# Layer-1 attention: paired key-block order, first-pass units spread over the items of a group, and score, exponential and PSUM hand-offs carried across head groups

A Trainium2 kernel in raw Bass, reviewed for correctness before it was run.

## The reference

~~~python
import numpy as np
import jax
import jax.numpy as jnp
def _softmax(x, axis=-1):
    return jax.nn.softmax(x, axis=axis)
def _gelu(x):
    return jax.nn.gelu(x, approximate=True)
def _silu(x):
    return jax.nn.silu(x)
def _sigmoid(x):
    return jax.nn.sigmoid(x)
def _layernorm(x, axis=-1, eps=1e-05):
    m = jnp.mean(x, axis=axis, keepdims=True)
    v = jnp.var(x, axis=axis, keepdims=True)
    return (x - m) / jnp.sqrt(v + eps)
def _scatter_add(tgt, idx, src, axis=0):
    return tgt.at[idx].add(src)
def _segment_sum(src, seg, n):
    return jax.ops.segment_sum(src, seg, n)
kernel_name = 'mk_prb_d2_jaxref_r8_f3d73e'
def setup_inputs(seed: int=0):
    np.random.seed(seed)
    _w = jnp.asarray
    def _L0_attn_setup():
        import jax, jax.numpy as jnp
        import numpy as np
        B, T, DM = (2, 512, 256)
        H, HKV, HD, CHUNK = (16, 4, 128, 128)
        N_REP = H // HKV
        def _chunked_attention(q, k, v):
            b, h, tq, d = q.shape
            tk = k.shape[2]
            n_chunks = tk // CHUNK
            scale = 1.0 / np.sqrt(d).astype(np.float32)
            k_chunks = k.reshape(b, h, n_chunks, CHUNK, d).transpose(2, 0, 1, 3, 4)
            v_chunks = v.reshape(b, h, n_chunks, CHUNK, d).transpose(2, 0, 1, 3, 4)
            starts = (jnp.arange(n_chunks) * CHUNK).astype(jnp.int32)
            q_pos = jnp.arange(tq)[:, None]
            def step(carry, xs):
                m, s, o = carry
                kc, vc, st = xs
                scores = scale * jnp.einsum('bhqd,bhkd->bhqk', q, kc)
                k_pos = st + jnp.arange(CHUNK)[None, :]
                mask = k_pos > q_pos
                scores = jnp.where(mask[None, None], -jnp.inf, scores)
                chunk_max = scores.max(axis=-1)
                new_max = jnp.maximum(m, chunk_max)
                exp_new = jnp.exp(scores - new_max[..., None])
                chunk_sum = exp_new.sum(axis=-1)
                scale_prev = jnp.exp(m - new_max)
                new_sum = scale_prev * s + chunk_sum
                new_out = scale_prev[..., None] * o + jnp.einsum('bhqk,bhkd->bhqd', exp_new, vc)
                return ((new_max, new_sum, new_out), None)
            init = (jnp.full((b, h, tq), -jnp.inf, jnp.float32), jnp.zeros((b, h, tq), jnp.float32), jnp.zeros((b, h, tq, d), jnp.float32))
            (m, s, o), _ = jax.lax.scan(step, init, (k_chunks, v_chunks, starts))
            return o / s[..., None]
        key = jax.random.key(seed)
        ks = jax.random.split(key, 5)
        s = 0.02
        return {'x': jax.random.normal(ks[0], (B, T, DM), jnp.float32), 'wq': jax.random.normal(ks[1], (DM, H * HD), jnp.float32) * s, 'wk': jax.random.normal(ks[2], (DM, HKV * HD), jnp.float32) * s, 'wv': jax.random.normal(ks[3], (DM, HKV * HD), jnp.float32) * s, 'wo': jax.random.normal(ks[4], (H * HD, DM), jnp.float32) * s}
    _L0_attn_in = _L0_attn_setup()
    def _L0_ffn_setup():
        import jax, jax.numpy as jnp
        import numpy as np
        HIDDEN = 256
        INTER = 688
        LUT_SIZE = 16
        def _ghost_linear(x, idx, lut):
            w = lut[idx]
            return jnp.einsum('bsh,oh->bso', x, w)
        key = jax.random.key(seed)
        k_x, k_lut, k_g, k_u, k_d = jax.random.split(key, 5)
        x = jax.random.normal(k_x, (2, 512, HIDDEN), dtype=jnp.float32)
        lut = jax.random.normal(k_lut, (LUT_SIZE,), dtype=jnp.float32) * 0.02
        gate_idx = jax.random.randint(k_g, (INTER, HIDDEN), 0, LUT_SIZE, dtype=jnp.int32)
        up_idx = jax.random.randint(k_u, (INTER, HIDDEN), 0, LUT_SIZE, dtype=jnp.int32)
        down_idx = jax.random.randint(k_d, (HIDDEN, INTER), 0, LUT_SIZE, dtype=jnp.int32)
        return {'x': x, 'lut': lut, 'gate_idx': gate_idx, 'up_idx': up_idx, 'down_idx': down_idx}
    _L0_ffn_in = _L0_ffn_setup()
    def _L1_attn_setup():
        import jax, jax.numpy as jnp
        import numpy as np
        D_MODEL = 256
        NUM_HEADS = 16
        D_HEAD = D_MODEL // NUM_HEADS
        key = jax.random.key(seed)
        kx, kq, kk, kv, ko = jax.random.split(key, 5)
        std = np.sqrt(2.0 / (D_MODEL + D_MODEL)).astype(np.float32)
        def tn(k):
            return std * jax.random.truncated_normal(k, -3.0, 3.0, (D_MODEL, D_MODEL), dtype=jnp.float32)
        return {'x': jax.random.normal(kx, (4, 256, D_MODEL), dtype=jnp.float32), 'w_q': tn(kq), 'w_k': tn(kk), 'w_v': tn(kv), 'w_o': tn(ko)}
    _L1_attn_in = _L1_attn_setup()
    def _L1_ffn_setup():
        import jax, jax.numpy as jnp
        import numpy as np
        B, S, H, I, E, NS, TOPK = (2, 128, 256, 176, 8, 1, 2)
        SCALE = 1.0
        key = jax.random.key(seed)
        ks = jax.random.split(key, 8)
        init = lambda k, shp: jax.random.normal(k, shp, dtype=jnp.float32) * 0.02
        return dict(x=jax.random.normal(ks[0], (B, S, H), dtype=jnp.float32), router_w=init(ks[1], (E, H)), shared_gate=init(ks[2], (I, H)), shared_up=init(ks[3], (I, H)), shared_down=init(ks[4], (H, I)), w_gate=init(ks[5], (E, I, H)), w_up=init(ks[6], (E, I, H)), w_down=init(ks[7], (E, H, I)))
    _L1_ffn_in = _L1_ffn_setup()
    _d = {'L0_attn_x': _L0_attn_in['x'], 'L0_attn_wq': _L0_attn_in['wq'], 'L0_attn_wk': _L0_attn_in['wk'], 'L0_attn_wv': _L0_attn_in['wv'], 'L0_attn_wo': _L0_attn_in['wo'], 'L0_ffn_lut': _L0_ffn_in['lut'], 'L0_ffn_gate_idx': _L0_ffn_in['gate_idx'], 'L0_ffn_up_idx': _L0_ffn_in['up_idx'], 'L0_ffn_down_idx': _L0_ffn_in['down_idx'], 'L1_attn_w_q': _L1_attn_in['w_q'], 'L1_attn_w_k': _L1_attn_in['w_k'], 'L1_attn_w_v': _L1_attn_in['w_v'], 'L1_attn_w_o': _L1_attn_in['w_o'], 'L1_ffn_router_w': _L1_ffn_in['router_w'], 'L1_ffn_shared_gate': _L1_ffn_in['shared_gate'], 'L1_ffn_shared_up': _L1_ffn_in['shared_up'], 'L1_ffn_shared_down': _L1_ffn_in['shared_down'], 'L1_ffn_w_gate': _L1_ffn_in['w_gate'], 'L1_ffn_w_up': _L1_ffn_in['w_up'], 'L1_ffn_w_down': _L1_ffn_in['w_down']}
    _x0 = _d['L0_attn_x']
    _d['L0_attn_x'] = jax.random.normal(jax.random.fold_in(jax.random.key(seed), 1), (1, 1024, 256), dtype=_x0.dtype)
    del _x0
    return _d
def reference(L0_attn_x, L0_attn_wq, L0_attn_wk, L0_attn_wv, L0_attn_wo, L0_ffn_lut, L0_ffn_gate_idx, L0_ffn_up_idx, L0_ffn_down_idx, L1_attn_w_q, L1_attn_w_k, L1_attn_w_v, L1_attn_w_o, L1_ffn_router_w, L1_ffn_shared_gate, L1_ffn_shared_up, L1_ffn_shared_down, L1_ffn_w_gate, L1_ffn_w_up, L1_ffn_w_down):
    def _L0_attn_ref(x, wq, wk, wv, wo):
        import jax, jax.numpy as jnp
        import numpy as np
        B, T, DM = (2, 512, 256)
        H, HKV, HD, CHUNK = (16, 4, 128, 128)
        N_REP = H // HKV
        def _chunked_attention(q, k, v):
            b, h, tq, d = q.shape
            tk = k.shape[2]
            n_chunks = tk // CHUNK
            scale = 1.0 / np.sqrt(d).astype(np.float32)
            k_chunks = k.reshape(b, h, n_chunks, CHUNK, d).transpose(2, 0, 1, 3, 4)
            v_chunks = v.reshape(b, h, n_chunks, CHUNK, d).transpose(2, 0, 1, 3, 4)
            starts = (jnp.arange(n_chunks) * CHUNK).astype(jnp.int32)
            q_pos = jnp.arange(tq)[:, None]
            def step(carry, xs):
                m, s, o = carry
                kc, vc, st = xs
                scores = scale * jnp.einsum('bhqd,bhkd->bhqk', q, kc)
                k_pos = st + jnp.arange(CHUNK)[None, :]
                mask = k_pos > q_pos
                scores = jnp.where(mask[None, None], -jnp.inf, scores)
                chunk_max = scores.max(axis=-1)
                new_max = jnp.maximum(m, chunk_max)
                exp_new = jnp.exp(scores - new_max[..., None])
                chunk_sum = exp_new.sum(axis=-1)
                scale_prev = jnp.exp(m - new_max)
                new_sum = scale_prev * s + chunk_sum
                new_out = scale_prev[..., None] * o + jnp.einsum('bhqk,bhkd->bhqd', exp_new, vc)
                return ((new_max, new_sum, new_out), None)
            init = (jnp.full((b, h, tq), -jnp.inf, jnp.float32), jnp.zeros((b, h, tq), jnp.float32), jnp.zeros((b, h, tq, d), jnp.float32))
            (m, s, o), _ = jax.lax.scan(step, init, (k_chunks, v_chunks, starts))
            return o / s[..., None]
        b, t, _ = x.shape
        q = (x @ wq).reshape(b, t, H, HD)
        k = (x @ wk).reshape(b, t, HKV, HD)
        v = (x @ wv).reshape(b, t, HKV, HD)
        k = jnp.repeat(k, N_REP, axis=2)
        v = jnp.repeat(v, N_REP, axis=2)
        q = q.transpose(0, 2, 1, 3)
        k = k.transpose(0, 2, 1, 3)
        v = v.transpose(0, 2, 1, 3)
        out = _chunked_attention(q, k, v)
        out = out.transpose(0, 2, 1, 3).reshape(b, t, H * HD)
        return out @ wo
    def _L0_ffn_ref(x, lut, gate_idx, up_idx, down_idx):
        import jax, jax.numpy as jnp
        import numpy as np
        HIDDEN = 256
        INTER = 688
        LUT_SIZE = 16
        def _ghost_linear(x, idx, lut):
            w = lut[idx]
            return jnp.einsum('bsh,oh->bso', x, w)
        gate = _ghost_linear(x, gate_idx, lut)
        up = _ghost_linear(x, up_idx, lut)
        h = jax.nn.silu(gate) * up
        return _ghost_linear(h, down_idx, lut)
    def _L1_attn_ref(x, w_q, w_k, w_v, w_o):
        import jax, jax.numpy as jnp
        import numpy as np
        D_MODEL = 256
        NUM_HEADS = 16
        D_HEAD = D_MODEL // NUM_HEADS
        b, s, _ = x.shape
        def split_heads(t):
            return t.reshape(b, s, NUM_HEADS, D_HEAD).transpose(0, 2, 1, 3)
        q = split_heads(x @ w_q)
        k = split_heads(x @ w_k)
        v = split_heads(x @ w_v)
        scale = 1.0 / np.sqrt(D_HEAD).astype(np.float32)
        scores = jnp.einsum('bhqd,bhkd->bhqk', q, k) * scale
        causal = jnp.tril(jnp.ones((s, s), dtype=bool))
        scores = jnp.where(causal, scores, -jnp.inf)
        probs = jax.nn.softmax(scores, axis=-1)
        attn = jnp.einsum('bhqk,bhkd->bhqd', probs, v)
        attn = attn.transpose(0, 2, 1, 3).reshape(b, s, D_MODEL)
        return attn @ w_o
    def _L1_ffn_ref(x, router_w, shared_gate, shared_up, shared_down, w_gate, w_up, w_down):
        import jax, jax.numpy as jnp
        import numpy as np
        B, S, H, I, E, NS, TOPK = (2, 128, 256, 176, 8, 1, 2)
        SCALE = 1.0
        Bs, Ss, Hs = x.shape
        flat = x.reshape(-1, Hs)
        N = flat.shape[0]
        g = flat @ shared_gate.T
        u = flat @ shared_up.T
        shared_out = jax.nn.sigmoid(g) * u @ shared_down.T
        logits = flat @ router_w.T
        weights = jax.nn.softmax(logits, axis=-1)
        top_w, top_idx = jax.lax.top_k(weights, TOPK)
        top_w = top_w * SCALE
        comb = jnp.zeros_like(weights).at[jnp.arange(N)[:, None], top_idx].add(top_w)
        xb = flat.astype(jnp.bfloat16)
        wg = w_gate.astype(jnp.bfloat16)
        wu = w_up.astype(jnp.bfloat16)
        wd = w_down.astype(jnp.bfloat16)
        ge = jnp.einsum('nh,eih->nei', xb, wg)
        ue = jnp.einsum('nh,eih->nei', xb, wu)
        he = jax.nn.sigmoid(ge) * ue
        de = jnp.einsum('nei,ehi->neh', he, wd)
        routed = (comb.astype(jnp.bfloat16)[:, :, None] * de).astype(jnp.float32).sum(axis=1)
        return x + shared_out.reshape(Bs, Ss, Hs) + routed.reshape(Bs, Ss, Hs)
    x = L0_attn_x
    xn = _layernorm(x, axis=-1)
    x = x + _L0_attn_ref(xn, L0_attn_wq, L0_attn_wk, L0_attn_wv, L0_attn_wo) + _L0_ffn_ref(xn, L0_ffn_lut, L0_ffn_gate_idx, L0_ffn_up_idx, L0_ffn_down_idx)
    xn = _layernorm(x, axis=-1)
    x = x + _L1_attn_ref(xn, L1_attn_w_q, L1_attn_w_k, L1_attn_w_v, L1_attn_w_o) + _L1_ffn_ref(xn, L1_ffn_router_w, L1_ffn_shared_gate, L1_ffn_shared_up, L1_ffn_shared_down, L1_ffn_w_gate, L1_ffn_w_up, L1_ffn_w_down)
    return x
_drawn_inputs = setup_inputs
def setup_inputs(seed=0):
    import zlib
    import numpy as np
    out = dict(_drawn_inputs(seed))
    spreads = {}
    factors = {'L0_attn_wq': 8.0,
     'L0_attn_wk': 8.0,
     'L1_ffn_router_w': 8.0,
     'L1_ffn_shared_gate': 47.91,
     'L1_ffn_w_gate': 8.0,
     'L1_ffn_w_up': 8.0,
     'L1_ffn_w_down': 8.0,
     'L1_ffn_shared_up': 3.432,
     'L1_ffn_shared_down': 3.432}
    for name, (base, spread) in spreads.items():
        noise = np.random.default_rng([zlib.crc32(name.encode()), seed]).standard_normal(out[name].shape)
        drawn = base * np.exp(spread * noise) if base else spread * noise
        out[name] = jnp.asarray(drawn.astype(out[name].dtype))
    for name, factor in factors.items():
        out[name] = (out[name] * factor).astype(out[name].dtype)
    return out
~~~

## The kernel before

This version passed the check below.

Parts that the change does not touch are left out, as marked.

~~~python
from contextlib import ExitStack
import concourse.bass as bass
from concourse import mybir
ALU = mybir.AluOpType
ACT = mybir.ActivationFunctionType
F32 = mybir.dt.float32
F32R = mybir.dt.float32r
BF16 = mybir.dt.bfloat16
I32 = mybir.dt.int32
U32 = mybir.dt.uint32
AX_X = mybir.AxisListType.X
P = 128
T = 1024
D = 256
TT = T // P
KT = D // P
BANK = 512
HALVES = T // BANK
EPS = 1e-5
HD0 = 128
G = 4
HG = 4
QKV = (HG + 2) * HD0
SCALE0 = float(HD0) ** -0.5
BLOCKS = TT * (TT + 1) // 2
ENTRIES = BLOCKS + TT
# ... lines 27 to 29 left out
LUT = 16
WCOLS = IT0 * P * KT
PIECE = 3 * WCOLS // G
# ... lines 33 to 36 left out
TERMS = ("HH", "HM", "MH", "HL", "LH", "MM")
SPLIT = 3
KS = len(TERMS) * HD1
ITEMS = HG * TT
E = 8
INTER1 = 176
REST1 = INTER1 - P
XT = E + E // 2
REST_AT = P // 2
BIG = 3.0e38
def causal_width(i):
    return (i + 1) * P
def key_chunks(i):
# ... lines 50 to 55 left out
SCORES = [(i, h) for i in range(TT) for h in range(0, HG, heads_at_once(i))]
SCORE_NO = {key: n for n, key in enumerate(SCORES)}
SLOTS = len(SCORES) + TT
PROJECT_AT = (23, 24, 24, 25, 26, 26, 27, 28, 28, 29, 29, 29)
LOOK_UPS = "001111111111111111111111222220"
O_AFTER = 2
# ... lines 62 to 86 left out
STEPS = attention_steps()
ENTRY_NO = {(s[1], s[2]): n for n, s in enumerate([s for s in STEPS if s[0] == "T"])}
BLOCK_NO = {(s[1], s[2]): n for n, s in enumerate([s for s in STEPS if s[0] == "V"])}
ENTRY_AT = {n: key for key, n in ENTRY_NO.items()}
FIRST_ENTRY = [ENTRY_AT[min(n for n, key in ENTRY_AT.items() if key[0] == u)] for u in range(TT)]
def is_block(key):
    return key[1] <= key[0]
def two_layers(nc, x, wqkv0, wo0, lut, idx0, w1, router, shared, wg1, wu1, wd1, pick, out):
    ctx = ExitStack()
    with ctx:
        def sem(name):
            return ctx.enter_context(nc.semaphore(name))
        SIZE = {F32: 4, F32R: 4, I32: 4, U32: 4, BF16: 2}
# ... lines 100 to 109 left out
        ps = ctx.enter_context(nc.psum_tensor("ps", [P, 8, BANK], F32))
        T_BANK, O_BANK, Y_BANK = 4, 6, 7
        keep = Region(-(-nc.sbuf_base // 32) * 32)
        acc = keep.tile("acc", [P, TT, D], F32)
        xn = keep.tile("xn", [P, TT, D], F32)
        xh = keep.tile("xh", [P, KT, T], F32R)
        xl = keep.tile("xl", [P, KT, T], F32R)
        ident = keep.tile("ident", [P, P], F32)
        identb = keep.tile("identb", [P, P], BF16)
        maskb = keep.tile("maskb", [P, P], BF16)
        maskt = keep.tile("maskt", [P, P], BF16)
        stats = keep.tile("stats", [P, TT, 6], F32)
        mv = keep.tile("mv", [P, TT, 2], F32)
        ln = keep.tile("ln", [P, 6, TT], F32)
        iota_i = keep.tile("iota_i", [P, TT, E], I32)
        lut_sb = keep.tile("lut_sb", [P, LUT], F32)
        nmin = keep.tile("nmin", [P, 2, HG], F32)
        ssum = keep.tile("ssum", [P, 2, HG], F32)
        rsum = keep.tile("rsum", [P, 2, HG], F32)
        looked = Region(keep.at)
        w0 = looked.tile("w0", [P, 3 * WCOLS], F32)
        parted = Region(keep.at)
        part_q = {c: parted.tile("part_q" + c, [P, KT, T], BF16) for c in "HML"}
        part_k = {c: parted.tile("part_k" + c, [P, KT, T], BF16) for c in "HML"}
        staged = Region(keep.at)
        w1_st = staged.tile("w1_st", [P, KT, 4 * D], F32)
        sh_st = staged.tile("sh_st", [P, 3, 2 * D], F32)
        rest_at = max(looked.at, parted.at, staged.at)
        ra = Region(rest_at)
        kh = ra.tile("kh", [P, T], F32R)
        kl = ra.tile("kl", [P, T], F32R)
        vh = ra.tile("vh", [P, TT, P], F32R)
        vl = ra.tile("vl", [P, TT, P], F32R)
        qh = ra.tile("qh", [P, HG, T], F32R)
        ql = ra.tile("ql", [P, HG, T], F32R)
        wq_st = ra.tile("wq_st", [P, KT, QKV], F32)
        wq_h = ra.tile("wq_h", [P, KT, QKV], F32R)
        wq_l = ra.tile("wq_l", [P, KT, QKV], F32R)
        wo_st = ra.tile("wo_st", [P, HG, D], F32)
        wo_h = ra.tile("wo_h", [P, HG, D], F32R)
        wo_l = ra.tile("wo_l", [P, HG, D], F32R)
        prob = ra.tile("prob", [P, 2, HG, T], F32)
        PT_RING = 3
        pth = ra.tile("pth", [P, PT_RING, BANK], F32R)
        ptl = ra.tile("ptl", [P, PT_RING, BANK], F32R)
        rbc = ra.tile("rbc", [P, BANK], F32)
        on = ra.tile("on", [P, BANK], F32)
        oh = ra.tile("oh", [P, 2, BANK], F32R)
        ol = ra.tile("ol", [P, 2, BANK], F32R)
        idx_st = ra.tile("idx_st", [P, PIECE], I32)
        idxb = ra.tile("idxb", [P, PIECE], BF16)
        hit = ra.tile("hit", [P, 2, PIECE // 2], BF16)
        rm = Region(rest_at)
        hid0h = rm.tile("hid0h", [P, IT0, BANK], F32R)
        hid0l = rm.tile("hid0l", [P, IT0, BANK], F32R)
        act0 = rm.tile("act0", [P, 2, BANK], F32)
        hid0 = rm.tile("hid0", [P, 2, BANK], F32)
        assert rm.at - rest_at >= 4 * T * SIZE[F32]
        w0h = rm.tile("w0h", [P, 3 * WCOLS], F32R)
        w0l = rm.tile("w0l", [P, 3 * WCOLS], F32R)
        rl = Region(rm.at)
        w1o_h = rl.tile("w1o_h", [P, KT, D], F32R)
        w1o_l = rl.tile("w1o_l", [P, KT, D], F32R)
        xg = rl.tile("xg", [P, KT, XT * P], BF16)
        xu = rl.tile("xu", [P, KT, XT * P], BF16)
        xd = rl.tile("xd", [P, XT, D], BF16)
        sel = rl.tile("sel", [E, XT * P], BF16)
        rt_st = rl.tile("rt_st", [P, KT, E], F32)
        rt_h = rl.tile("rt_h", [P, KT, E], F32R)
        rt_l = rl.tile("rt_l", [P, KT, E], F32R)
        hidden = Region(rl.at)
        w1_h = rl.tile("w1_h", [P, KT, 3 * D], F32R)
        w1_l = rl.tile("w1_l", [P, KT, 3 * D], F32R)
        xhid = hidden.tile("xhid", [P, XT, BANK], BF16)
# ... lines 184 to 186 left out
        qs = rs.tile("qs", [KS + SPLIT, H1, T], BF16)
        ks = rs.tile("ks", [KS + SPLIT, H1, T], BF16)
        assert rs.at <= rm.at
        xb = behind.tile("xb", [P, KT, T], BF16)
        rout = behind.tile("rout", [P, 8, TT * E], F32)
        top_i = behind.tile("top_i", [P, TT, E], U32)
        comb = behind.tile("comb", [P, TT, E], BF16)
        iota8 = behind.tile("iota8", [P, TT, E], F32)
        moe = Region(behind.at)
        sh_h = moe.tile("sh_h", [P, 3, 2 * D], F32R)
        sh_l = moe.tile("sh_l", [P, 3, 2 * D], F32R)
        hid1h = moe.tile("hid1h", [P, 2 * HALVES, BANK], F32R)
        hid1l = moe.tile("hid1l", [P, 2 * HALVES, BANK], F32R)
        routed = Region(moe.at)
        diff = Region(moe.at).tile("diff", [P, 2, BANK], F32)
        act1 = moe.tile("act1", [P, 2, BANK], F32)
        hid1 = moe.tile("hid1", [P, 2, BANK], F32)
        xact = routed.tile("xact", [P, 2, BANK], BF16)
        xraw = routed.tile("xraw", [P, 2, BANK], BF16)
        xw = routed.tile("xw", [P, 2, BANK], BF16)
        combt = routed.tile("combt", [E, T], BF16)
        a1 = Region(behind.at)
        PT1_RING = 4
        pt1 = a1.tile("pt1", [P, PT1_RING, T], F32)
        r1 = Region(keep.at)
        vg = r1.tile("vg", [P, TT, HG, 32], F32)
        att = r1.tile("att", [P, TT, D], F32)
        ot = r1.tile("ot", [P, T], F32)
        rows = r1.tile("rows", [SPLIT * HG, T], BF16)
        low = r1.tile("low", [P, 3, ITEMS], F32)
        lowb = r1.tile("lowb", [P, TT, SPLIT, HG], BF16)
        rden = r1.tile("rden", [P, TT, HG], F32)
# ... lines 219 to 246 left out
        s_ct, s_combt = sem("s_ct"), sem("s_combt")
        a_sc, a_min, a_low, a_t, a_row, a_dma = (sem("a_" + n) for n in ("sc", "min", "low", "t", "row", "dma"))
        b_s, b_e, b_v, b_o, b_t, b_att = (sem("b_" + n) for n in ("s", "e", "v", "o", "t", "att"))
        s_vz, s_vg, s_ones, s_scratch = sem("s_vz"), sem("s_vg"), sem("s_ones"), sem("s_scratch")
        s_at, s_ath, s_atl, f_y, f_add = (sem(n) for n in ("s_at", "s_ath", "s_atl", "f_y", "f_add"))
        block = ctx.enter_context(nc.Block())
        scratch = nc.dram_tensor("scratch", (2, SPLIT, D, T), BF16, kind="Internal").ap()
        STACK_DMAS = 2 * len(TERMS)
        PJ = 12
        CHUNKS = [("k", 0), ("k", 1)] + [("q", h, c) for c in range(2) for h in range(HG)] + [("v", 0), ("v", 1)]
        def steps(more):
            kept = [st for st in STEPS if more or st[0] != "P" or st[1] in (0, 2, 4, 6)]
            return [("W", st[1] // 2) if st[0] == "P" and not more else st for st in kept]
        def f32(ap):
            return ap.bitcast(F32)
        def half_cols(half):
            return slice(half * BANK, (half + 1) * BANK)
        def query_width(n):
            return (TT - n % TT) * P
        def low_rows():
            return ps[0:SPLIT * HG, A_BANK, :].bitcast(BF16)
        WIDE = next(i for i in range(TT) if causal_width(i) > BANK) * HG
        PER_HALF = [list(range(WIDE // HALVES * half, WIDE // HALVES * (half + 1)))
                    + list(range(WIDE + (ITEMS - WIDE) // HALVES * half, WIDE + (ITEMS - WIDE) // HALVES * (half + 1)))
                    for half in range(HALVES)]
        FIRST_PASS = [n for half in PER_HALF for n in half]
        BESIDE_HIDDEN = len(PER_HALF[0]) - (ITEMS - WIDE) // HALVES
        BESIDE_DOWN = (ITEMS - WIDE) // (TT // 2)
        def first_bank(k):
            return 6 + k % 2 if FIRST_PASS[k] < WIDE else 2 * (k % 2)
        def beside_hidden(half, it):
            at = half * len(PER_HALF[0])
            return range(at + BESIDE_HIDDEN * it // XT, at + BESIDE_HIDDEN * (it + 1) // XT)
        def beside_down(pair):
            at = (pair // 2 + 1) * BESIDE_HIDDEN + pair * BESIDE_DOWN
            return range(at, at + BESIDE_DOWN)
        O1_BANK, A_BANK = 4, 6
        def softmax_end(u):
            return SCORE_NO[(u, HG - heads_at_once(u))] + 1
        def unit_scores(i, h):
            s = 2 * (SCORE_NO[(i, h)] % 2)
            n = heads_at_once(i)
            return ps[:, s:s + 2, :].rearrange("p b n -> p (b n)")[:, 0:n * score_stride(i)].rearrange(
                "p (h k) -> p h k", h=n)[:, :, 0:causal_width(i)]
        def score_slot(h, w):
            return ps[:, 2 * (h % 2):2 * (h % 2) + 2, :].rearrange("p b n -> p (b n)")[:, 0:w]
        def pair_cols(t):
            return ps[:, 6 + t % 4 // 2, t % 2 * D:(t % 2 + 1) * D]
        def rows0(it):
            return P if it < IT0 - 1 else LAST0
        def rows1(it):
            return P if it == 0 else REST1
        CHUNKS1 = [(s, mt, half) for s in "qk" for mt in range(KT) for half in range(HALVES)] + [
            ("v", t, t + 1) for t in range(0, TT, 2)]
# ... lines 301 to 305 left out
        def _(sp):
# ... lines 307 to 323 left out
            sp.dma_start(sh_st[:], shared).then_inc(s_sh, 16)
            for side, (parts, stack) in enumerate(((part_q, qs), (part_k, ks))):
                for mt in range(KT):
                    sp.wait_ge(p1_parts, side * KT * HALVES + (mt + 1) * HALVES)
# ... lines 328 to 334 left out
            for g in range(G1):
                sp.wait_ge(a_row, g + 1)
                for n in range(SPLIT):
                    sp.dma_start(qs[KS + n:KS + n + 1, g * HG:(g + 1) * HG, :],
# ... lines 339 to 417 left out
        def _(act):
            def normalise(layer):
                act.wait_ge(s_var, layer + 1)
                act.activation(ln[:, 1, :], ln[:, 0, :], ACT.Sqrt).then_inc(s_sd, 1)
                for c in range(KT * HALVES):
                    act.wait_ge(s_xt, layer * KT * HALVES + c + 1)
                    cols = half_cols(c % HALVES)
                    act.activation(xh[:, c // HALVES, cols], ps[:, c, :], ACT.Copy).then_inc(s_xth, 1)
                    if layer == 1:
                        act.activation(xb[:, c // HALVES, cols], ps[:, c, :], ACT.Copy).then_inc(s_xb, 1)
            normalise(0)
            def projected(g, c):
# ... lines 430 to 442 left out
            def large_weights(n):
                cols = slice(n * WCOLS // 2, (n + 1) * WCOLS // 2)
                act.activation(w0h[:, cols], w0[:, cols], ACT.Copy).then_inc(w0_h, 1)
            def group(g, more):
                for st in steps(more):
                    if st[0] == "P":
                        projected(g + 1, st[1])
                    elif st[0] == "W":
                        act.wait_ge(ex, G * len(SCORES))
                        large_weights(st[1])
                    elif st[0] == "E":
                        _, i, h0 = st
                        act.wait_ge(nm, g * len(SCORES) + SCORE_NO[(i, h0)] + 1)
                        if i >= 2:
                            act.wait_ge(tr, g * ENTRIES + ENTRY_NO[(i - 2, i - 2)] + 1)
# ... lines 458 to 463 left out
                    elif st[0] == "T":
# ... lines 465 to 468 left out
                        if is_block(key):
                            b = BLOCK_NO[key]
                            if b >= PT_RING:
                                act.wait_ge(pvb, g * BLOCKS + b - PT_RING + 1)
                            act.activation(pth[:, b % PT_RING, :], src, ACT.Copy).then_inc(tr_h, 1)
                        else:
                            u = key[0]
                            if u >= 1:
                                act.wait_ge(onorm, g * TT + u)
                            act.activation(rbc[:], src, ACT.Copy).then_inc(tr_r, 1)
            for c in range(PJ):
                projected(0, c)
            with act.Fori(0, G - 1) as g:
                group(g, True)
            group(G - 1, False)
            act.wait_ge(s_piece, G * 4 * LUT)
            for n in range(4, 6):
                large_weights(n)
            def hidden_parts(n, ready, large, hidden_, r, signal, it):
                act.wait_ge(ready, n + 1)
                act.activation(large[0:r, it, :], hidden_[0:r, n % 2, :], ACT.Copy).then_inc(signal, 1)
            for n in range(HALVES * IT0):
                it, r = n % IT0, rows0(n % IT0)
# ... lines 492 to 498 left out
            for c, (side, a_, b_) in enumerate(CHUNKS1):
# ... lines 500 to 504 left out
                if side == "v":
                    act.wait_ge(s_res, 1)
                    ins = act.activation(v1[:, a_:a_ + 2, :], src, ACT.Copy)
                else:
                    parts, scale = (part_q, -SCALE1) if side == "q" else (part_k, 1.0)
                    ins = act.activation(parts["H"][:, a_, half_cols(b_)], src, ACT.Copy, scale=scale)
                ins.then_inc(p1_h, 1)
                if 1 <= c <= 2 * KT * HALVES:
                    side, mt, half = CHUNKS1[c - 1]
                    act.wait_ge(p1_diff, c)
                    act.activation((part_q if side == "q" else part_k)["M"][:, mt, half_cols(half)],
                                   diff[:, (c - 1) % 2, :], ACT.Copy).then_inc(p1_mid, 1)
            act.wait_ge(s_lgx, 1)
            act.activation(rout[:, 2, :], rout[:, 1, :], ACT.Exp).then_inc(s_e8, 1)
            act.wait_ge(p1_parts, 2 * KT * HALVES)
            for n in range(HALVES * 2):
# ... lines 521 to 524 left out
                    hidden_parts(n - 1, sh_hid, hid1h, hid1, rows1((n - 1) % 2), sh_hh, n - 1)
            hidden_parts(n, sh_hid, hid1h, hid1, rows1(1), sh_hh, n)
            act.wait_ge(s_ct, 1)
            act.activation(combt[:], comb_rows(), ACT.Copy).then_inc(s_combt, 1)
            for n in range(HALVES * XT):
                act.wait_ge(x_gu, n + 1)
                act.activation(xact[:, n % 2, :], ps[:, 2 * (n % 2), :], ACT.Sigmoid).then_inc(x_act, 1)
                act.wait_ge(x_wp, n + 1)
                if n >= 2:
                    act.wait_ge(x_hid, n - 1)
                act.activation(xw[:, n % 2, :], ps[:, 4 + n % 2, :], ACT.Copy).then_inc(x_w, 1)
            def values(g):
                act.activation(vg[:, :, :, 0:HD1],
                               v1[:, :, bass.ds(g * (HG * HD1), HG * HD1)].rearrange("p t (h d) -> p t h d", h=HG),
                               ACT.Copy).then_inc(s_vg, 1)
            def group1(g, more):
                for n in range(ITEMS):
                    w = query_width(n)
                    act.wait_ge(b_s, g * ITEMS + n + 1)
                    if n >= PT1_RING:
                        act.wait_ge(b_v, g * ITEMS + n - PT1_RING + 1)
                    act.activation(pt1[:, n % PT1_RING, 0:w], score_slot(n, w), ACT.Exp, scale=-1.0).then_inc(b_e, 1)
                act.wait_ge(b_v, (g + 1) * ITEMS)
                if more:
                    values(g + 1)
                for c in range(HALVES):
                    act.activation(ot[:, half_cols(c)], ps[:, O1_BANK + c, :], ACT.Copy).then_inc(b_o, 1)
            act.wait_ge(s_vz, 2)
            act.wait_ge(p1_h, len(CHUNKS1))
            values(0)
            with act.Fori(0, G1 - 1) as g:
                group1(g, True)
            group1(G1 - 1, False)
            for c in range(KT * HALVES):
                act.wait_ge(s_at, c + 1)
                act.activation(xh[:, c // HALVES, half_cols(c % HALVES)], ps[:, c, :], ACT.Copy).then_inc(s_ath, 1)
        @block.vector
        def _(dve):
            chain = [0]
            def link(ins):
                chain[0] += 1
                ins.then_inc(s_dve, 1)
                dve.wait_ge(s_dve, chain[0])
            def normalise(layer):
                for t in range(TT):
                    ins = dve.bn_stats(stats[:, t, :], acc[:, t, :])
# ... lines 571 to 584 left out
                for c in range(KT * HALVES):
                    dve.wait_ge(s_xth, layer * KT * HALVES + c + 1)
                    if layer == 1:
                        dve.wait_ge(s_xb, c + 1)
                    kt, cols = c // HALVES, half_cols(c % HALVES)
                    dve.tensor_tensor(xl[:, kt, cols], ps[:, c, :], f32(xh[:, kt, cols]),
                                      ALU.subtract).then_inc(s_xtl, 1)
# ... lines 592 to 628 left out
            def small_weights(n):
                dve.wait_ge(w0_h, n + 1)
                cols = slice(n * WCOLS // 2, (n + 1) * WCOLS // 2)
                dve.tensor_tensor(w0l[:, cols], w0[:, cols], f32(w0h[:, cols]), ALU.subtract).then_inc(w0_l, 1)
            def group(g, more):
                for st in steps(more):
                    if st[0] == "P":
# ... lines 636 to 638 left out
                    elif st[0] == "M":
                        _, i, h = st
                        n = heads_at_once(i)
                        dve.wait_ge(sc, g * len(SCORES) + SCORE_NO[(i, h)] + 1)
                        dve.tensor_reduce(nmin[:, i % 2, h:h + n], unit_scores(i, h), AX_X, ALU.min).then_inc(nm, 1)
                    elif st[0] == "L":
                        look_up(g, st[1])
                    elif st[0] == "T":
                        key = st[1:]
                        m = ENTRY_NO[key]
                        if key == FIRST_ENTRY[key[0]]:
                            u = key[0]
                            dve.wait_ge(ex, g * len(SCORES) + softmax_end(u))
                            dve.reciprocal(rsum[:, u % 2, :], ssum[:, u % 2, :]).then_inc(rc, 1)
                        if is_block(key):
# ... lines 654 to 746 left out
            dve.tensor_tensor(comb[:], by_expert(6), by_expert(3), ALU.mult).then_inc(s_comb, 1)
            def minima(g, n, bank, k):
                i = n // HG
                w = causal_width(i)
                dve.wait_ge(a_sc, g * ITEMS + k + 1)
                dve.tensor_reduce(low[:, 0, n:n + 1],
                                  ps[:, bank:bank + -(-w // BANK), :].rearrange("p b n -> p (b n)")[:, 0:w], AX_X,
# ... lines 754 to 771 left out
            for half in range(HALVES):
                for it in range(XT):
# ... lines 774 to 781 left out
                    for k in beside_hidden(half, it):
                        minima(0, FIRST_PASS[k], first_bank(k), k)
                weighted(n)
                for pair in range(2 * half, 2 * half + 2):
                    add_pair(pair, x_y, x_add)
                    for k in beside_down(pair):
                        minima(0, FIRST_PASS[k], first_bank(k), k)
            def minima_parts(g):
                base = g * (2 * SPLIT - 1)
                dve.wait_ge(a_min, (g + 1) * ITEMS)
                by = [low[:, m, :].rearrange("p (t h) -> p t h", t=TT) for m in range(3)]
                dve.tensor_scalar(lowb[:, :, 0, :], by[0], -1.0, None, ALU.mult).then_inc(a_low, 1)
                dve.wait_ge(a_low, base + 1)
                dve.scalar_tensor_tensor(out=by[1], in0=by[0], scalar=-1.0, in1=lowb[:, :, 0, :],
                                         op0=ALU.mult, op1=ALU.subtract).then_inc(a_low, 1)
                dve.wait_ge(a_low, base + 2)
                dve.tensor_copy(lowb[:, :, 1, :], by[1]).then_inc(a_low, 1)
                dve.wait_ge(a_low, base + 3)
                dve.tensor_tensor(by[2], by[1], lowb[:, :, 1, :], ALU.subtract).then_inc(a_low, 1)
                dve.wait_ge(a_low, base + 4)
                dve.tensor_copy(lowb[:, :, 2, :], by[2]).then_inc(a_low, 1)
            def minima_rows(g):
                dve.wait_ge(a_t, g + 1)
                dve.tensor_copy(rows[:], low_rows()).then_inc(a_row, 1)
            def outputs(g):
                dve.wait_ge(b_t, g + 1)
                o = ps[:, A_BANK:A_BANK + 2, :].rearrange("p b (t h d) -> p (b t) h d", t=4, h=HG)
                dve.reciprocal(rden[:], o[:, :, :, HD1]).then_inc(b_att, 1)
                dve.wait_ge(b_att, g * 3 + 1)
                for c in range(2):
                    t = slice(c * 4, c * 4 + 4)
                    r = rden[:, t, :].rearrange("p t (h a) -> p t h a", a=1).broadcast_to([P, 4, HG, HD1])
                    dst = att[:, t, bass.ds(g * (HG * HD1), HG * HD1)].rearrange("p t (h d) -> p t h d", h=HG)
                    dve.tensor_tensor(dst, o[:, t, :, 0:HD1], r, ALU.mult).then_inc(b_att, 1)
            minima_parts(0)
            minima_rows(0)
            with dve.Fori(0, G1 - 1) as g:
                for n in range(ITEMS):
                    minima(g + 1, n, A_BANK, n)
                minima_parts(g + 1)
                minima_rows(g + 1)
                outputs(g)
            outputs(G1 - 1)
            for c in range(KT * HALVES):
                dve.wait_ge(s_ath, c + 1)
                kt, cols = c // HALVES, half_cols(c % HALVES)
                dve.tensor_tensor(xl[:, kt, cols], ps[:, c, :], f32(xh[:, kt, cols]), ALU.subtract).then_inc(s_atl, 1)
            for t in range(TT):
                add_tile(f_y, t, t, 4 + t % 4, f_add)
        @block.tensor
        def _(pe):
            def mm(out_, l, r, first, last, **kw):
                return pe.matmul(out_, l, r, start=first, stop=last, skip_group_check=True, **kw)
            def mm3(o, lh, ll, rh, rl, first, last):
                mm(o, lh, rh, first, False)
                mm(o, lh, rl, False, False)
                return mm(o, ll, rh, False, last)
            def transpose_input(layer):
                for c in range(KT * HALVES):
# ... lines 841 to 848 left out
            def project(g, c):
# ... lines 850 to 855 left out
                if chunk[0] == "v":
                    first = True
                    for a in range(4):
                        tok = slice((chunk[1] * 4 + a) * P, (chunk[1] * 4 + a + 1) * P)
                        o = bank[:, a * P:(a + 1) * P]
                        w = slice((HG + 1) * P, (HG + 2) * P)
                        for kt in range(KT):
                            ins = mm(o, xh[:, kt, tok], wq_h[:, kt, w], first, False)
                            first = False
                            ins = mm(o, xh[:, kt, tok], wq_l[:, kt, w], False, False)
                            ins = mm(o, xl[:, kt, tok], wq_h[:, kt, w], False, a == 3 and kt == KT - 1)
                else:
                    half = chunk[-1]
                    head = HG if chunk[0] == "k" else chunk[1]
                    w = slice(head * P, (head + 1) * P)
                    tok = slice(half * BANK, (half + 1) * BANK)
                    for kt in range(KT):
                        mm(bank, wq_h[:, kt, w], xh[:, kt, tok], kt == 0, False)
                        mm(bank, wq_h[:, kt, w], xl[:, kt, tok], False, False)
                        ins = mm(bank, wq_l[:, kt, w], xh[:, kt, tok], False, kt == KT - 1)
                ins.then_inc(pj, 1)
            def group(g, more):
                for st in steps(more):
                    if st[0] == "P":
                        if st[1] == 0:
                            pe.wait_ge(ex, (g + 1) * len(SCORES))
                        project(g + 1, st[1])
                    elif st[0] == "S":
# ... lines 884 to 887 left out
                        if n >= 2:
                            pe.wait_ge(ex, g * len(SCORES) + n - 1)
                        tok = slice(i * P, (i + 1) * P)
                        scores_ = unit_scores(i, h)
# ... lines 892 to 902 left out
                    elif st[0] == "T":
# ... lines 904 to 913 left out
                        if is_block(key):
                            pe.wait_ge(ex, g * len(SCORES) + softmax_end(u))
                        else:
                            pe.wait_ge(rc, g * TT + u + 1)
# ... lines 918 to 925 left out
                    elif st[0] == "V":
# ... lines 927 to 934 left out
                        mm(o, vh[:, j, :], ptl[:, r, :], False, False)
                        mm(o, vl[:, j, :], pth[:, r, :], False, j == u).then_inc(pvb, 1)
                    elif st[0] == "O":
                        u = st[1]
# ... lines 939 to 1010 left out
            ins.then_inc(s_lg, 1)
            def first_pass(g, n, bank, read):
                i, h = n // HG, n % HG
                if read > 0:
                    pe.wait_ge(a_min, g * ITEMS + read)
                query = qs[0:KS, g * HG + h, i * P:(i + 1) * P]
                chunks = key_chunks(i)
                for c, (k0, m) in enumerate(chunks):
                    mm(ps[:, bank + c, 0:m], query, ks[0:KS, g * HG + h, k0:k0 + m], True, False)
                k0, m = chunks[-1]
                mm(ps[:, bank + len(chunks) - 1, m - P:m], identb[:], maskb[:], False, True).then_inc(a_sc, 1)
            def first_group_pass(k):
                if k == 0:
                    pe.wait_ge(s_stack, 16 * STACK_DMAS)
                first_pass(0, FIRST_PASS[k], first_bank(k), k - 1)
            pe.wait_ge(s_shsplit, 2)
            pe.wait_ge(p1_h, len(CHUNKS1))
            for half in range(HALVES):
                for it in range(2):
# ... lines 1030 to 1032 left out
                    for which in range(2):
                        for kt in range(KT):
                            w, cols = slice(kt * D + it * P, kt * D + (it + 1) * P), half_cols(half)
                            ins = mm3(ps[:, 2 + 2 * (n % 2) + which, :], sh_h[:, which, w], sh_l[:, which, w],
                                      xh[:, kt, cols], xl[:, kt, cols], kt == 0, kt == KT - 1)
                    ins.then_inc(sh_gu, 1)
            for pair in range(TT // 2):
                if pair >= 2:
                    pe.wait_ge(sh_add, pair - 1)
                for it in range(2):
# ... lines 1043 to 1045 left out
                    for t in (2 * pair, 2 * pair + 1):
                        tok = slice(t % 4 * P, (t % 4 + 1) * P)
                        ins = mm3(pair_cols(t), hid1h[0:r, n, tok], hid1l[0:r, n, tok],
                                  sh_h[0:r, 2, w], sh_l[0:r, 2, w], it == 0 and t % 2 == 0, it == 1 and t % 2 == 1)
                ins.then_inc(sh_y, 1)
            pe.wait_ge(s_comb, 1)
# ... lines 1052 to 1057 left out
            for half in range(HALVES):
                for it in range(XT):
                    n = half * XT + it
                    if n >= 2:
                        pe.wait_ge(x_raw, n - 1)
                    if half > 0 and it == 0:
                        pe.wait_ge(a_min, half * len(PER_HALF[0]))
                        pe.wait_ge(x_add, 2 * half)
                    for which, w_ in enumerate((xg, xu)):
                        for kt in range(KT):
                            ins = mm(ps[:, 2 * (n % 2) + which, :], w_[:, kt, it * P:(it + 1) * P],
                                     xb[:, kt, half_cols(half)], kt == 0, kt == KT - 1)
                    ins.then_inc(x_gu, 1)
                    if n >= 2:
                        pe.wait_ge(x_w, n - 1)
                    mm(ps[:, 4 + n % 2, :], sel[:, it * P:(it + 1) * P], combt[:, half_cols(half)],
                       True, True).then_inc(x_wp, 1)
                    for k in beside_hidden(half, it):
                        first_group_pass(k)
                pe.wait_ge(a_min, half * len(PER_HALF[0]) + BESIDE_HIDDEN)
                for pair in range(2 * half, 2 * half + 2):
                    if pair >= 2:
                        pe.wait_ge(x_add, pair - 1)
                    for it in range(XT):
                        pe.wait_ge(x_hid, half * XT + it + 1)
                        for t in (2 * pair, 2 * pair + 1):
                            tok = slice(t % 4 * P, (t % 4 + 1) * P)
                            ins = mm(pair_cols(t), xhid[:, it, tok], xd[:, it, :],
                                     it == 0 and t % 2 == 0, it == XT - 1 and t % 2 == 1)
                    ins.then_inc(x_y, 1)
                    for k in beside_down(pair):
                        first_group_pass(k)
            def minima_rows(g):
                pe.wait_ge(a_low, (g + 1) * (2 * SPLIT - 1))
                for t in range(TT):
                    ins = pe.transpose(low_rows()[:, t * P:(t + 1) * P],
                                       lowb[:, t, :, :].rearrange("p s h -> p (s h)"), identb[:])
                ins.then_inc(a_t, 1)
            def scores(g, n):
                h, j = n // TT, n % TT
                w = query_width(n)
                if n == 0:
                    pe.wait_ge(a_dma, (g + 1) * (16 * SPLIT))
                if n >= 2:
                    pe.wait_ge(b_e, g * ITEMS + n - 1)
                keys = ks[:, g * HG + h, j * P:(j + 1) * P]
                for c, q0 in enumerate(range(0, w, BANK)):
                    m = min(BANK, w - q0)
                    ins = mm(ps[:, 2 * (n % 2) + c, 0:m], keys,
                             qs[:, g * HG + h, j * P + q0:j * P + q0 + m], True, c > 0 or False)
                mm(ps[:, 2 * (n % 2), 0:P], identb[:], maskt[:], False, True).then_inc(b_s, 1)
            def weigh(g, n):
                h, j = n // TT, n % TT
                pe.wait_ge(b_e, g * ITEMS + n + 1)
                if n == 0:
                    pe.wait_ge(s_vg, g + 1)
                for c in range(HALVES):
                    q0 = max(j * P, c * BANK)
                    q1 = (c + 1) * BANK
                    if q0 >= q1:
                        continue
                    ins = mm(ps[32 * h:32 * h + 32, O1_BANK + c, q0 - c * BANK:BANK], vg[:, j, h, :],
                             pt1[:, n % PT1_RING, q0 - j * P:q1 - j * P], j == 0, j == (q1 // P) - 1)
                ins.then_inc(b_v, 1)
            def group1(g, more):
                scores(g, 0)
                for n in range(ITEMS):
                    if more and n < ITEMS // 2:
                        first_pass(g + 1, 2 * n, A_BANK, 2 * n)
                    if n + 1 < ITEMS:
                        scores(g, n + 1)
                    if more and n < ITEMS // 2:
                        first_pass(g + 1, 2 * n + 1, A_BANK, 2 * n + 1)
                    if more and n == ITEMS // 2 + 4:
                        minima_rows(g + 1)
                    weigh(g, n)
                if more:
                    pe.wait_ge(a_row, g + 2)
                pe.wait_ge(b_o, (g + 1) * HALVES)
                for t in range(TT):
                    ins = pe.transpose(ps[:, A_BANK + t // 4, (t % 4) * P:(t % 4 + 1) * P],
                                       ot[:, t * P:(t + 1) * P], ident[:])
                ins.then_inc(b_t, 1)
                pe.wait_ge(b_att, (g + 1) * 3)
            pe.wait_ge(s_ones, 1)
            pe.wait_ge(x_add, TT // 2)
            minima_rows(0)
            with pe.Fori(0, G1 - 1) as g:
                group1(g, True)
            group1(G1 - 1, False)
            for c in range(KT * HALVES):
                kt, half = c // HALVES, c % HALVES
                for a in range(4):
                    ins = pe.transpose(ps[:, c, a * P:(a + 1) * P], att[:, half * 4 + a, kt * P:(kt + 1) * P],
                                       ident[:])
                ins.then_inc(s_at, 1)
            pe.wait_ge(s_atl, KT * HALVES)
            for t in range(TT):
                if t >= 4:
                    pe.wait_ge(f_add, t - 3)
                tok = slice(t * P, (t + 1) * P)
                for kt in range(KT):
                    ins = mm3(ps[:, 4 + t % 4, 0:D], xh[:, kt, tok], xl[:, kt, tok], w1o_h[:, kt, :],
                              w1o_l[:, kt, :], kt == 0, kt == KT - 1)
                ins.then_inc(f_y, 1)
def kernel(**inputs):
# ... lines 1164 to 1207 left out
    arrays = {k: c(v) for k, v in arrays.items()}
    nc = bacc.Bacc("TRN2", target_bir_lowering=False, num_devices=1)
    ap = [nc.dram_tensor(k, v.shape, mybir.dt.from_np(v.dtype), kind="ExternalInput").ap() for k, v in arrays.items()]
    out = nc.dram_tensor("out", (T, D), F32, kind="ExternalOutput").ap()
# ... lines 1212 to 1215 left out
~~~

## The change

The change keeps TensorE busy across the four head groups of the second layer's attention. Key blocks are visited in the order 0, 7, 1, 6, 2, 5, 3, 4, so wide and narrow items alternate. The next group's minimum-finding matmuls are paced over items 1 to 23 by width, and narrow units alternate between banks 6 and 7. The first score tile and exponential of the next group are issued before the current group ends. The end-of-group wait on `b_att` moves to where the next group needs banks 6 and 7, with an initial increment from a `memset` of `rden`.

~~~diff
--- before.py
+++ after.py
@@ -260,10 +260,27 @@
         def f32(ap):
             return ap.bitcast(F32)
         def half_cols(half):
             return slice(half * BANK, (half + 1) * BANK)
+        KEY_ORDER = [b for j in range(TT // 2) for b in (j, TT - 1 - j)]
+        def key_block(n):
+            return KEY_ORDER[n % TT]
         def query_width(n):
-            return (TT - n % TT) * P
+            return (TT - key_block(n)) * P
+        ROWS_AT = ITEMS - TT + 3
+        def pace():
+            item = [query_width(n) + P for n in range(1, ITEMS - TT)]
+            unit = [causal_width(n // HG) + BANK for n in range(ITEMS)]
+            begun = [0]
+            for n in range(len(item)):
+                done = sum(item[:n + 1]) / sum(item)
+                begun.append(sum(sum(unit[:k + 1]) <= done * sum(unit) + 1 for k in range(ITEMS)))
+            return begun + [ITEMS] * (ITEMS - len(begun))
+        BEGUN = pace()
+        def units_beside(n):
+            return range(BEGUN[n - 1] if n else 0, BEGUN[n])
+        def unit_bank(n):
+            return A_BANK + (n % 2 if n < WIDE else 0)
         def low_rows():
             return ps[0:SPLIT * HG, A_BANK, :].bitcast(BF16)
         WIDE = next(i for i in range(TT) if causal_width(i) > BANK) * HG
         PER_HALF = [list(range(WIDE // HALVES * half, WIDE // HALVES * (half + 1)))
@@ -536,23 +553,29 @@
             def values(g):
                 act.activation(vg[:, :, :, 0:HD1],
                                v1[:, :, bass.ds(g * (HG * HD1), HG * HD1)].rearrange("p t (h d) -> p t h d", h=HG),
                                ACT.Copy).then_inc(s_vg, 1)
+            def exponential(g, n):
+                w = query_width(n)
+                act.wait_ge(b_s, g * ITEMS + n + 1)
+                act.activation(pt1[:, n % PT1_RING, 0:w], score_slot(n, w), ACT.Exp, scale=-1.0).then_inc(b_e, 1)
             def group1(g, more):
-                for n in range(ITEMS):
-                    w = query_width(n)
-                    act.wait_ge(b_s, g * ITEMS + n + 1)
+                for n in range(1, ITEMS):
                     if n >= PT1_RING:
                         act.wait_ge(b_v, g * ITEMS + n - PT1_RING + 1)
-                    act.activation(pt1[:, n % PT1_RING, 0:w], score_slot(n, w), ACT.Exp, scale=-1.0).then_inc(b_e, 1)
+                    exponential(g, n)
+                if more:
+                    act.wait_ge(b_v, (g + 1) * ITEMS - PT1_RING + 1)
+                    exponential(g + 1, 0)
                 act.wait_ge(b_v, (g + 1) * ITEMS)
+                for c in range(HALVES):
+                    act.activation(ot[:, half_cols(c)], ps[:, O1_BANK + c, :], ACT.Copy).then_inc(b_o, 1)
                 if more:
                     values(g + 1)
-                for c in range(HALVES):
-                    act.activation(ot[:, half_cols(c)], ps[:, O1_BANK + c, :], ACT.Copy).then_inc(b_o, 1)
             act.wait_ge(s_vz, 2)
             act.wait_ge(p1_h, len(CHUNKS1))
             values(0)
+            exponential(0, 0)
             with act.Fori(0, G1 - 1) as g:
                 group1(g, True)
             group1(G1 - 1, False)
             for c in range(KT * HALVES):
@@ -806,19 +829,21 @@
             def outputs(g):
                 dve.wait_ge(b_t, g + 1)
                 o = ps[:, A_BANK:A_BANK + 2, :].rearrange("p b (t h d) -> p (b t) h d", t=4, h=HG)
                 dve.reciprocal(rden[:], o[:, :, :, HD1]).then_inc(b_att, 1)
-                dve.wait_ge(b_att, g * 3 + 1)
+                dve.wait_ge(b_att, g * 3 + 2)
                 for c in range(2):
                     t = slice(c * 4, c * 4 + 4)
                     r = rden[:, t, :].rearrange("p t (h a) -> p t h a", a=1).broadcast_to([P, 4, HG, HD1])
                     dst = att[:, t, bass.ds(g * (HG * HD1), HG * HD1)].rearrange("p t (h d) -> p t h d", h=HG)
                     dve.tensor_tensor(dst, o[:, t, :, 0:HD1], r, ALU.mult).then_inc(b_att, 1)
             minima_parts(0)
             minima_rows(0)
+            dve.wait_ge(a_row, 1)
+            dve.memset(rden[:], 1.0).then_inc(b_att, 1)
             with dve.Fori(0, G1 - 1) as g:
                 for n in range(ITEMS):
-                    minima(g + 1, n, A_BANK, n)
+                    minima(g + 1, n, unit_bank(n), n)
                 minima_parts(g + 1)
                 minima_rows(g + 1)
                 outputs(g)
             outputs(G1 - 1)
@@ -1093,9 +1118,9 @@
                     ins = pe.transpose(low_rows()[:, t * P:(t + 1) * P],
                                        lowb[:, t, :, :].rearrange("p s h -> p (s h)"), identb[:])
                 ins.then_inc(a_t, 1)
             def scores(g, n):
-                h, j = n // TT, n % TT
+                h, j = n // TT, key_block(n)
                 w = query_width(n)
                 if n == 0:
                     pe.wait_ge(a_dma, (g + 1) * (16 * SPLIT))
                 if n >= 2:
@@ -1103,12 +1128,12 @@
                 keys = ks[:, g * HG + h, j * P:(j + 1) * P]
                 for c, q0 in enumerate(range(0, w, BANK)):
                     m = min(BANK, w - q0)
                     ins = mm(ps[:, 2 * (n % 2) + c, 0:m], keys,
-                             qs[:, g * HG + h, j * P + q0:j * P + q0 + m], True, c > 0 or False)
+                             qs[:, g * HG + h, j * P + q0:j * P + q0 + m], True, c > 0)
                 mm(ps[:, 2 * (n % 2), 0:P], identb[:], maskt[:], False, True).then_inc(b_s, 1)
             def weigh(g, n):
-                h, j = n // TT, n % TT
+                h, j = n // TT, key_block(n)
                 pe.wait_ge(b_e, g * ITEMS + n + 1)
                 if n == 0:
                     pe.wait_ge(s_vg, g + 1)
                 for c in range(HALVES):
@@ -1116,20 +1141,21 @@
                     q1 = (c + 1) * BANK
                     if q0 >= q1:
                         continue
                     ins = mm(ps[32 * h:32 * h + 32, O1_BANK + c, q0 - c * BANK:BANK], vg[:, j, h, :],
-                             pt1[:, n % PT1_RING, q0 - j * P:q1 - j * P], j == 0, j == (q1 // P) - 1)
+                             pt1[:, n % PT1_RING, q0 - j * P:q1 - j * P], j == 0, j == TT // 2 - 1 + c)
                 ins.then_inc(b_v, 1)
             def group1(g, more):
-                scores(g, 0)
                 for n in range(ITEMS):
-                    if more and n < ITEMS // 2:
-                        first_pass(g + 1, 2 * n, A_BANK, 2 * n)
+                    if more and n == 1:
+                        pe.wait_ge(b_att, g * 3 + 1)
                     if n + 1 < ITEMS:
                         scores(g, n + 1)
-                    if more and n < ITEMS // 2:
-                        first_pass(g + 1, 2 * n + 1, A_BANK, 2 * n + 1)
-                    if more and n == ITEMS // 2 + 4:
+                    elif more:
+                        scores(g + 1, 0)
+                    for m in units_beside(n) if more else ():
+                        first_pass(g + 1, m, unit_bank(m), m if m >= WIDE else m - 1)
+                    if more and n == ROWS_AT:
                         minima_rows(g + 1)
                     weigh(g, n)
                 if more:
                     pe.wait_ge(a_row, g + 2)
@@ -1137,15 +1163,16 @@
                 for t in range(TT):
                     ins = pe.transpose(ps[:, A_BANK + t // 4, (t % 4) * P:(t % 4 + 1) * P],
                                        ot[:, t * P:(t + 1) * P], ident[:])
                 ins.then_inc(b_t, 1)
-                pe.wait_ge(b_att, (g + 1) * 3)
             pe.wait_ge(s_ones, 1)
             pe.wait_ge(x_add, TT // 2)
             minima_rows(0)
+            scores(0, 0)
             with pe.Fori(0, G1 - 1) as g:
                 group1(g, True)
             group1(G1 - 1, False)
+            pe.wait_ge(b_att, G1 * 3 + 1)
             for c in range(KT * HALVES):
                 kt, half = c // HALVES, c % HALVES
                 for a in range(4):
                     ins = pe.transpose(ps[:, c, a * P:(a + 1) * P], att[:, half * 4 + a, kt * P:(kt + 1) * P],
~~~

## The check

The check is the build for the chip, then a run in the instruction-level simulator with its race detector on. The run must end, and the outputs must be finite and agree with the reference within bounds. The ways it can end:

A. it passes
B. a data race: two accesses to the same memory (SBUF, PSUM or DRAM) that nothing orders, a PSUM bank conflict among them
C. a semaphore race: a wait that different increments can meet, or an increment or clear that is not ordered with a wait and can change what the wait sees
D. deadlock or hang: instructions wait on each other for ever, whether the build finds the cycle, the simulator stops, or the run times out
E. NaN or inf turns up in an output or on the way
F. wrong values: finite, but they differ from the reference by more than the check allows
G. a read of memory that was never written or still holds another tile's data, or an access out of bounds
H. the build refuses the kernel: no space, an operand or instruction that the hardware rules do not allow, or a check of the builder such as low-precision accumulation
I. the chip stops the program with an error

## The review, before the run

**Pacing.** `BEGUN` has 32 entries: 0, 0, 4, 5, 8, 9, 11, 12, 15 and so on, reaching 32 at index 23. All 32 units are therefore issued by item 23, and `minima_rows(g + 1)` at item 27 comes after them. `pace()` runs before `WIDE` and `A_BANK` are bound but uses neither.

**First-pass banks.** Narrow unit m uses bank 6 + m%2 and waits for m-1 minima, which covers unit m-2, the last user of its bank. Wide units (m ≥ 16) take both banks and wait for m minima. DVE reads the same `unit_bank(n)`. Safe.

**Score banks 0 to 3.** `scores(g + 1, 0)` reuses the banks of item 30, and `weigh(g, 30)` has already waited on that exponential. `scores(g + 1, 1)` follows `weigh(g, 31)`. The order of `b_s` and `b_e` on PE and ACT matches: (g,1) to (g,31), then (g+1,0). Safe.

**`pt1` ring.** `exponential(g + 1, 0)` waits for `b_v` ≥ 32g+29, so item 28 has left slot 0. Items 1 to 3 of the next group follow the wait for all 32. Safe.

**Accumulation.** Key block 0 comes first for each head and starts both halves over its whole quadrant. The last block is 3 for half 0 and 4 for half 1, as `j == TT // 2 - 1 + c` says. Safe.

**`ot`, `vg`, banks 4 and 5.** ACT copies after all `weigh`; PE waits on `b_o`, then on `s_vg`. Safe.

**`rows` and `a_dma`.** `scores(g, 0)` waits for 48(g+1) before `minima_rows(g + 1)`, so `rows` is not overwritten under its DMA. PE reaches item 27 before it needs the next `a_dma` at item 31, so there is no cycle.

**`b_att` counts.** The `memset` gives 1 and each `outputs` gives 3. The DVE wait `g * 3 + 2` covers the reciprocal, and the final `G1 * 3 + 1` = 13 covers everything. The `memset` of `rden` follows `a_row` ≥ 1. The counts are right.

**Banks 6 and 7 between groups: least trust.** `outputs(g)` reads both banks on DVE, and PE's `ot` transposes write both at the end of every group. The old order was `pe.wait_ge(b_att, (g + 1) * 3)` after each group's transposes. It is replaced by `if more and n == 1: pe.wait_ge(b_att, g * 3 + 1)`. The Fori trips g = 0, 1, 2 wait for 1, 4 and 7, which covers `outputs(0)` and `outputs(1)`.

The last call is `group1(G1 - 1, False)`, so it skips the wait. It should need `b_att` ≥ 10 to know that `outputs(2)` has read banks 6 and 7. Its transposes are preceded only by `pe.wait_ge(b_o, 8)`.

Other paths do not close the gap:
- In group 3, PE waits on `b_e`, `s_vg` and `b_o`, all from ACT.
- ACT waits on `b_s` and `b_v`, both from PE.
- The last DVE signals PE takes, `a_row` ≥ 4 and `a_dma` ≥ 192, come from `minima_rows(3)`, which DVE runs before `outputs(2)`.
- The wait for 13 comes after the transposes have been issued.

So DVE's reciprocal and two multiplies of `outputs(2)` are unordered with PE's writes of group 3 into the same bytes. About a group of PE work lies between them, so the values would probably be right. A detector that goes by semaphore order still sees a write after an unordered read, in the same banks and quadrants. The Trainium skill's PSUM page asks for semaphore guards by bank and quadrant.

**Build and numerics.** Dynamic indices use expressions already present, and widths stay within a bank per matmul. Only summation order changes.

Chances: A 19%, B 72%, C 3%, D 2%, E 0.5%, F 1.5%, G 1%, H 0.5%, I 0.5%.

Forecast: B.

## The result

The version failed with a data race.

~~~text
PsumBankConflict: PSUM bank conflict (core 0): PE WRITE(ps) and the earlier DVE READ(ps) both use PSUM bank 6, partitions 0-31, and nothing orders them: the earlier instruction is DVE instruction #1006 and engine PE is only synchronized with DVE instructions through #1004. Two engines may not access one 2048-byte PSUM bank within the same 32-partition quadrant at the same time, reads included and whether or not their bytes overlap (here partitions 0-127 on DVE and 0-127 on PE): the bank is one single-ported RAM per partition and the hardware does not arbitrate. On trn2 the NEFF runs to completion and NRT reports TRAINIUM_NC_ERROR_TYPE_PSUM_COLLISION (NRT_EXEC_COMPLETED_WITH_ERR, code 1004), a colliding read can return corrupted data and a colliding Activation or DVE write is mostly dropped; measured for every pairing of a PE write, an Activation read or write and a DVE read or write in one block, clean across quadrants and across banks. Order the two with a semaphore wait, or put them on different banks. (neuron-cc's scheduler fences such pairs, in a pass concourse does not run; Tile serializes the accesses to each PSUM bank.)
Prior Instruction I-3304 : DVE TensorTensor out=[dt.float32@att_134_set:R[DVE_tmp_3309][[2048, 128], [256, 4], [1, 64]]] in=[dt.float32@ps_set+3072:[[4096, 128], [32, 16], [1, 16]], dt.float32@rden_139_set:[[32, 128], [1, 16], [0, 16]]] op=AluOpType.mult  update:S[b_att]++1
Current Instruction I-7464 :  PE Matmult wait:S[b_o]>=8 out=[dt.float32@ps_set+3072:[[4096, 128], [1, 128]]] in=[dt.float32@ident_53_set:[[128, 128], [1, 128]], dt.float32@ot_135_set:[[1024, 128], [1, 128]]] start_tensor_calc=True stop_tensor_calc=True is_transpose=True tile_size=(128, 128) tile_position=(0, 0) 
~~~

## The repair

A later version passed the same check. Against the failing version:

~~~diff
--- before.py
+++ after.py
@@ -1153,18 +1153,20 @@
                     elif more:
                         scores(g + 1, 0)
                     for m in units_beside(n) if more else ():
                         first_pass(g + 1, m, unit_bank(m), m if m >= WIDE else m - 1)
                     if more and n == ROWS_AT:
                         minima_rows(g + 1)
                     weigh(g, n)
                 if more:
                     pe.wait_ge(a_row, g + 2)
+                else:
+                    pe.wait_ge(b_att, g * 3 + 1)
                 pe.wait_ge(b_o, (g + 1) * HALVES)
                 for t in range(TT):
                     ins = pe.transpose(ps[:, A_BANK + t // 4, (t % 4) * P:(t % 4 + 1) * P],
                                        ot[:, t * P:(t + 1) * P], ident[:])
                 ins.then_inc(b_t, 1)
             pe.wait_ge(s_ones, 1)
             pe.wait_ge(x_add, TT // 2)
             minima_rows(0)
             scores(0, 0)
~~~

## Why

The fault is a wait that moved and then no longer covers the last group. Banks 6 and 7 hold the transposed `ot` of a group. PE writes them at the end of each `group1`, and DVE reads them in `outputs(g)`. The passing version ended every `group1`, the last included, with `pe.wait_ge(b_att, (g + 1) * 3)`. No later PE write to those banks could then overtake the reads.

The change removes that line. It waits instead near the start of the next group, under `if more and n == 1:`, with `pe.wait_ge(b_att, g * 3 + 1)`.

**The counts.** The `memset` of `rden` adds 1 to `b_att`, and each `outputs` adds 3.
- In the three loop trips PE waits for 1, 4 and 7. The last of these proves `outputs(0)` and `outputs(1)`.
- `outputs(2)` is proved only by 10.
- The last call is `group1(G1 - 1, False)`, so `more` is false and no wait for 10 is made.
- The next wait on `b_att` is `pe.wait_ge(b_att, G1 * 3 + 1)`, which is 13. It stands after that group's transposes.

**The tool's message.**
- The PE instruction waits on `S[b_o]>=8`. The code has `(g + 1) * HALVES` with two halves, so g is 3, the last group. Its output, 128 columns from `ps_set+3072`, is the transpose for t = 0. Element 3072 is 6 × 512, the start of bank 6.
- The DVE instruction is the `tensor_tensor` multiply over c = 0. It reads from the same offset and increments `b_att`. Its output goes through a register offset, so it belongs to the `Fori` and not to `outputs(G1 - 1)`. PE has already waited for 7, so it must be the trip with g = 2.

**Why nothing else orders them.** In the last group PE waits only on `b_e`, `s_vg` and `b_o`, which ACT raises. The `a_dma` wait for that group was already made in trip 2, in `scores(g + 1, 0)`, and its count follows from DVE's `minima_rows(3)`. ACT waits in turn on `b_s` and `b_v`, which PE raises. PE's latest wait on DVE is `pe.wait_ge(a_row, g + 2)` at the end of trip 2. The copy that meets it comes before `outputs(2)` in DVE's order. The tool's "only synchronized with DVE instructions through #1004" fits this: #1004 as the copy into `rows`, #1005 as the reciprocal and #1006 as the first multiply. The numbering rule is not printed, so that match is a reading.

**The repair.** It adds an `else:` with `pe.wait_ge(b_att, g * 3 + 1)` just before the transposes. At g = 3 this waits for 10, the `memset` plus three whole `outputs`, so all DVE reads of trip 2 have finished. This is a real order, not a silenced check. It cannot form a cycle: `outputs(2)` needs `b_t` ≥ 3, which PE raised at the end of group 2. In the last group PE uses banks 6 and 7 only for these transposes, so waiting that late is enough. The repair has no other lines.

The new key order, the pacing, the bank alternation, the early score tile and the early exponential play no part in the fault. They are unchanged in the version that passed.

The run does not settle whether the two accesses would ever have overlapped in time. It also does not show what values the unrepaired version would have produced.

## On a chip

Possibly, but nothing shown proves it. The Trainium skill's page "PSUM — Partial Sum Buffer" says a TensorE write that meets a VectorE read in one bank and quadrant raises an error at status 1004, and the read may return wrong data; a DVE that ran late enough would also read group 3's values in place of group 2's. By the code, the whole last group of PE work lies between the two accesses, so a real meeting would need DVE to fall far behind.

## The review in hindsight

The forecast was right, and the unordered accesses that the review named include the pair that the tool reported. The deciding step was to evaluate the moved wait for the call that skips it: "The last call is `group1(G1 - 1, False)`, so it skips the wait. It should need `b_att` ≥ 10".

The review then closed each indirect path in turn: ACT's signals, `a_row`, `a_dma`, and the later wait for 13. That turned a suspicion into a forecast. Its remark that about a group of PE work lies between the accesses did not lead it to pass the version, since distance in time is not an order.

The run gives no ground to correct a count in it. Its guess that the values would probably be right is neither confirmed nor refuted, because the check stopped at the conflict.

## What to carry to other kernels

When a wait moves from the end of one loop body to the start of the next, evaluate it for the peeled last call as well as for the loop trips, above all when it falls under a flag such as `more`. For each reused PSUM bank, write down the count that proves the last reader finished, and find a wait for that count before the next writer. Check whether other semaphores close the gap by following who raises them. A long stretch of work between two accesses is not an order.
